# A change to a kernel

A Trainium2 kernel in Tile for eight cores. Each change is traced through the code before it is run; then its result is given, and at the end why.

## The inputs

From the reference program:

~~~python
kernel_name = 'mk_sandwich_d1_jaxref_r8_c62636'
~~~

The reference program's inputs, by name, type and shape, before any split over the cores:

~~~text
L0_attn_x: bfloat16 [16, 512, 128]
L0_attn_W_q: bfloat16 [128, 128]
L0_attn_b_q: bfloat16 [128]
L0_attn_W_k: bfloat16 [128, 128]
L0_attn_b_k: bfloat16 [128]
L0_attn_W_v: bfloat16 [128, 128]
L0_attn_b_v: bfloat16 [128]
L0_attn_W_o: bfloat16 [128, 128]
L0_attn_b_o: bfloat16 [128]
L0_attn_rel_k_table: bfloat16 [5, 8]
L0_attn_rel_v_table: bfloat16 [5, 8]
L0_ffn_router_w: bfloat16 [8, 128]
L0_ffn_router_bias: bfloat16 [8]
L0_ffn_sw1: bfloat16 [128, 256]
L0_ffn_sw3: bfloat16 [128, 256]
L0_ffn_sw2: bfloat16 [256, 128]
L0_ffn_ew1: bfloat16 [8, 128, 128]
L0_ffn_ew2: bfloat16 [8, 128, 128]
~~~

## The kernel

This version passes the check below.

~~~python
import concourse.bass as bass
from concourse import mybir
FP32 = mybir.dt.float32
BF = mybir.dt.bfloat16
AF = mybir.ActivationFunctionType
ALU = mybir.AluOpType
AX = mybir.AxisListType
H = 16
NE = 8
SCALE = 8.0 ** -0.5
EPS = 1e-5
def input_shard_spec():
    return {"L0_attn_x": (("core_a", "core_b", "hbm"), None, None)}
def kernel(tc, ins, outs):
    nc = tc.nc
    out = outs[0]
    g = {k.replace("L0_attn_", "").replace("L0_ffn_", ""): v for k, v in ins.items()}
    from contextlib import ExitStack
    with ExitStack() as st:
        cpool = st.enter_context(tc.sbuf_pool(name="const", bufs=1))
        wk = st.enter_context(tc.sbuf_pool(name="work", bufs=2))
        ppool = st.enter_context(tc.sbuf_pool(name="probs", bufs=4))
        big = st.enter_context(tc.psum_pool(name="big", bufs=2))
        accp = st.enter_context(tc.psum_pool(name="accp", bufs=2))
        misc = st.enter_context(tc.psum_pool(name="misc", bufs=2))
        def C(shape, dt, name):
            return cpool.tile(shape, dt, name=name)
        xt = C([128, 8, 128], BF, "xt")
        xv = g["x"][:, :, :].rearrange("b (t p) d -> p b t d", p=128)
        for lo, n in ((0, 2), (2, 2), (4, 4)):
            nc.sync.dma_start(out=xt[:, lo:lo + n, :], in_=xv[:, lo // 4, lo % 4:lo % 4 + n, :])
        xt2 = C([128, 4, 2, 128], BF, "xt2")
        w = {}
        for n, q in (("W_q", nc.scalar), ("W_k", nc.scalar), ("W_v", nc.sync)):
            w[n] = C([128, 128], BF, n)
            q.dma_start(out=w[n][:], in_=g[n][:, :])
        rows = C([11, 128], BF, "rows")
        nc.sync.dma_start(out=rows[8:9, :], in_=g["b_q"][:].unsqueeze(0))
        nc.sync.dma_start(out=rows[9:10, :], in_=g["b_k"][:].unsqueeze(0))
        nc.scalar.dma_start(out=rows[10:11, :], in_=g["b_v"][:].unsqueeze(0))
        nc.scalar.dma_start(out=rows[0:8, :], in_=g["router_w"][:, :])
        tabs = C([10, 8], BF, "tabs")
        nc.sync.dma_start(out=tabs[0:5, :], in_=g["rel_k_table"][:, :])
        nc.sync.dma_start(out=tabs[5:10, :], in_=g["rel_v_table"][:, :])
        bv_rep = C([128, 128], BF, "bv_rep")
        nc.scalar.dma_start(out=bv_rep[:], in_=g["b_v"][:].partition_broadcast(128))
        rv0_rep = C([128, 8], BF, "rv0_rep")
        nc.scalar.dma_start(out=rv0_rep[:], in_=g["rel_v_table"][0, :].partition_broadcast(128))
        w["W_o"] = C([128, 128], BF, "W_o")
        nc.sync.dma_start(out=w["W_o"][:], in_=g["W_o"][:, :])
        bo_rep = C([128, 128], BF, "bo_rep")
        nc.sync.dma_start(out=bo_rep[:], in_=g["b_o"][:].partition_broadcast(128))
        rb_rep = C([128, NE], BF, "rb_rep")
        nc.sync.dma_start(out=rb_rep[:], in_=g["router_bias"][:].partition_broadcast(128))
        sw1 = C([128, 256], BF, "sw1")
        nc.sync.dma_start(out=sw1[:], in_=g["sw1"][:, :])
        sw3 = C([128, 256], BF, "sw3")
        nc.sync.dma_start(out=sw3[:], in_=g["sw3"][:, :])
        sw2 = C([128, 2, 128], BF, "sw2")
        nc.sync.dma_start(out=sw2[:], in_=g["sw2"][:, :].rearrange("(c p) d -> p c d", p=128))
        ew1 = C([128, NE, 128], BF, "ew1")
        nc.sync.dma_start(out=ew1[:], in_=g["ew1"][:, :, :].rearrange("e p h -> p e h"))
        ew2 = C([128, NE, 128], BF, "ew2")
        nc.sync.dma_start(out=ew2[:], in_=g["ew2"][:, :, :].rearrange("e p h -> p e h"))
        nc.sync.dma_start(out=xt2[:], in_=g["x"][:, :, :].rearrange("b (u p i) d -> p (b u) i d", u=2, p=128, i=2))
        ident = C([128, 128], BF, "ident")
        nc.gpsimd.memset(ident[:], 0.0)
        nc.gpsimd.affine_select(out=ident[:], in_=ident[:], pattern=[[-1, 128]], compare_op=ALU.not_equal,
                                fill=1.0, base=0, channel_multiplier=1)
        identf = C([128, 128], FP32, "identf")
        nc.gpsimd.tensor_copy(out=identf[:], in_=ident[:])
        neghalf = C([128, 8], FP32, "neghalf")
        nc.gpsimd.memset(neghalf[:], -0.5)
        hm = C([128, H], FP32, "hm")
        nc.gpsimd.memset(hm[:], 1.0)
        nc.gpsimd.affine_select(out=hm[:], in_=hm[:], pattern=[[-8, H]], compare_op=ALU.is_ge,
                                fill=0.0, base=0, channel_multiplier=1)
        nc.gpsimd.affine_select(out=hm[:], in_=hm[:], pattern=[[8, H]], compare_op=ALU.is_ge,
                                fill=0.0, base=7, channel_multiplier=-1)
        bones = C([128, H, 8], BF, "bones")
        nc.gpsimd.tensor_copy(out=bones[:], in_=hm[:].unsqueeze(2).to_broadcast([128, H, 8]))
        pnum = C([128, H, 9], BF, "pnum")
        nc.gpsimd.memset(pnum[:], 0.0)
        nc.gpsimd.affine_select(out=pnum[:, :, 0:8], in_=pnum[:, :, 0:8], pattern=[[-8, H], [-1, 8]],
                                compare_op=ALU.not_equal, fill=1.0, base=0, channel_multiplier=1)
        pden = C([128, H, 9], BF, "pden")
        nc.gpsimd.memset(pden[:], 0.0)
        nc.gpsimd.tensor_scalar(out=pden[:, :, 8], in0=hm[:], scalar1=0.125, scalar2=0.0, op0=ALU.mult, op1=ALU.add)
        vaug = C([128, 8, H, 9], BF, "vaug")
        nc.gpsimd.memset(vaug[:, :, :, 8:9], 1.0)
        sel = C([128, NE, 128], BF, "sel")
        nc.gpsimd.memset(sel[:], 0.0)
        nc.gpsimd.affine_select(out=sel[:], in_=sel[:], pattern=[[-1, NE], [0, 128]], compare_op=ALU.not_equal,
                                fill=1.0, base=0, channel_multiplier=1)
        ones = C([128, 128], BF, "ones")
        nc.gpsimd.memset(ones[:], 1.0)
        comb = []
        for i in range(2):
            c = C([128, 2, 128], BF, f"comb{i}")
            nc.gpsimd.memset(c[:], 0.0)
            comb.append(c)
        bos = C([128, 128], BF, "bos")
        nc.gpsimd.tensor_scalar(out=bos[:], in0=bo_rep[:], scalar1=1.0 / 128, scalar2=0.0, op0=ALU.mult, op1=ALU.add)
        sw2h = C([128, 2, 128], BF, "sw2h")
        nc.gpsimd.tensor_scalar(out=sw2h[:], in0=sw2[:], scalar1=0.5, scalar2=0.0, op0=ALU.mult, op1=ALU.add)
        vb = C([128, H, 8], FP32, "vb")
        nc.gpsimd.tensor_tensor(out=vb[:], in0=bv_rep[:].rearrange("p (h d) -> p h d", d=8),
                                in1=rv0_rep[:].unsqueeze(1).to_broadcast([128, H, 8]), op=ALU.add)
        rb = C([128, NE], FP32, "rb")
        nc.gpsimd.tensor_copy(out=rb[:], in_=rb_rep[:])
        tabx = C([10, H, 8], BF, "tabx")
        nc.vector.tensor_copy(out=tabx[:], in_=tabs[:].unsqueeze(1).to_broadcast([10, H, 8]))
        ps_c = misc.tile([128, 32], FP32, name="ps_c", tag="m")
        nc.tensor.matmul(ps_c[:, 0:11], lhsT=rows[0:11, :], rhs=ident[0:11, 0:11], start=True, stop=True)
        nc.tensor.matmul(ps_c[:, 16:26], lhsT=tabx[:].rearrange("p h d -> p (h d)"),
                         rhs=ident[0:10, 0:10], start=True, stop=True)
        cols = C([128, 32], FP32, "cols")
        nc.vector.tensor_copy(out=cols[:, 0:11], in_=ps_c[:, 0:11])
        nc.vector.tensor_copy(out=cols[:, 16:26], in_=ps_c[:, 16:26])
        rwT = C([128, NE], FP32, "rwT")
        nc.vector.tensor_copy(out=rwT[:], in_=cols[:, 0:8])
        kb3 = C([128, 3], FP32, "kb3")
        nc.vector.tensor_scalar(out=kb3[:], in0=cols[:, 16:19], scalar1=cols[:, 9:10], scalar2=None, op0=ALU.add)
        vb3 = C([128, 3], FP32, "vb3")
        nc.vector.tensor_scalar(out=vb3[:], in0=cols[:, 21:24], scalar1=cols[:, 10:11], scalar2=None, op0=ALU.add)
        kd = C([128, 3], FP32, "kd")
        nc.vector.tensor_scalar(out=kd[:], in0=cols[:, 16:19], scalar1=cols[:, 16:17], scalar2=None, op0=ALU.subtract)
        def rstd_of(mv, n, name):
            ve = wk.tile([128, n], FP32, name=name + "_ve")
            nc.vector.tensor_scalar(out=ve[:], in0=mv[:, :, 1], scalar1=EPS, scalar2=None, op0=ALU.add)
            r = wk.tile([128, n], FP32, name=name + "_r")
            nc.gpsimd.tensor_tensor(out=r[:], in0=ve[:], in1=neghalf[:, 0:n], op=ALU.pow)
            return r
        def ln_stats(srcs, name):
            n = len(srcs)
            stt = wk.tile([128, n, 6], FP32, name=name + "_st")
            mv = wk.tile([128, n, 2], FP32, name=name + "_mv")
            for i, s in enumerate(srcs):
                nc.vector.bn_stats(out=stt[:, i, :], in_=s)
            for i in range(n):
                nc.vector.bn_aggr(out=mv[:, i, :], in_=stt[:, i, :])
            return mv, rstd_of(mv, n, name)
        xnT = C([128, 2, 512], BF, "xnT")
        QT = C([128, 2, 512], BF, "QT")
        K0 = C([128, 2, 512], BF, "K0")
        kpad = [C([128, H, 512], BF, f"kpad{b}") for b in range(2)]
        nc.gpsimd.memset(kpad[1][:], 0.0)
        numT = C([128, 2, 512], BF, "numT")
        denT = C([128, 2, 512], BF, "denT")
        def head(b, t0, nt):
            n, lo = 128 * nt, 128 * t0
            mv, r = ln_stats([xt[:, 4 * b + t0 + i, :] for i in range(nt)], "ln1")
            xn = wk.tile([128, nt, 128], BF, name="xn")
            for i in range(nt):
                nc.vector.tensor_scalar(out=xn[:, i, :], in0=xt[:, 4 * b + t0 + i, :], scalar1=mv[:, i, 0:1],
                                        scalar2=r[:, i:i + 1], op0=ALU.subtract, op1=ALU.mult)
            pt = misc.tile([128, nt, 128], BF, name="pt", tag="m")
            for i in range(nt):
                nc.tensor.transpose(pt[:, i, :], xn[:, i, :], ident[:])
            nc.vector.tensor_copy(out=xnT[:, b, lo:lo + n], in_=pt[:].rearrange("p a c -> p (a c)"))
            pk = misc.tile([128, n], FP32, name="pk", tag="m")
            nc.tensor.matmul(pk[:], lhsT=w["W_k"][:], rhs=xnT[:, b, lo:lo + n], start=True, stop=True)
            pq = misc.tile([128, n], FP32, name="pq", tag="m")
            nc.tensor.matmul(pq[:], lhsT=w["W_q"][:], rhs=xnT[:, b, lo:lo + n], start=True, stop=True)
            nc.scalar.activation(out=K0[:, b, lo:lo + n], in_=pk[:], func=AF.Identity, bias=kb3[:, 0:1])
            if b == 0:
                nc.vector.tensor_scalar(out=QT[:, b, lo:lo + n], in0=pq[:], scalar1=cols[:, 8:9],
                                        scalar2=None, op0=ALU.add)
            else:
                nc.scalar.activation(out=QT[:, b, lo:lo + n], in_=pq[:], func=AF.Identity, bias=cols[:, 8:9])
            pv = misc.tile([128, n], FP32, name="pv", tag="m")
            for i in range(nt):
                nc.tensor.matmul(pv[:, 128 * i:128 * i + 128], lhsT=xnT[:, b, lo + 128 * i:lo + 128 * i + 128],
                                 rhs=w["W_v"][:], start=True, stop=True)
            for h in range(H):
                if b == 0:
                    nc.vector.tensor_scalar(out=kpad[b][:, h, lo:lo + n], in0=K0[:, b, lo:lo + n],
                                            scalar1=hm[:, h:h + 1], scalar2=None, op0=ALU.mult)
                else:
                    nc.sync.dma_start(out=kpad[b][8 * h:8 * h + 8, h, lo:lo + n],
                                      in_=K0[8 * h:8 * h + 8, b, lo:lo + n])
                if h == 3:
                    nc.vector.tensor_tensor(out=vaug[:, 4 * b + t0:4 * b + t0 + nt, :, 0:8],
                                            in0=pv[:].rearrange("p (t h d) -> p t h d", t=nt, d=8),
                                            in1=vb[:].unsqueeze(1).to_broadcast([128, nt, H, 8]), op=ALU.add)
        def diag(b, lo, n):
            l1 = max(lo, 1)
            z = l1 - lo
            T = wk.tile([128, 2, n], BF, name="T")
            if z:
                nc.gpsimd.memset(T[:, 1, 0:1], 0.0)
            e = nc.vector
            e.scalar_tensor_tensor(out=T[:, 0, :], in0=K0[:, b, lo:lo + n], scalar=kd[:, 2:3],
                                   in1=QT[:, b, lo:lo + n], op0=ALU.add, op1=ALU.mult)
            e.scalar_tensor_tensor(out=T[:, 1, z:n], in0=K0[:, b, l1 - 1:lo + n - 1], scalar=kd[:, 1:2],
                                   in1=QT[:, b, l1:lo + n], op0=ALU.add, op1=ALU.mult)
            pc = big.tile([128, 2, n], FP32, name="pc", tag="S")
            for j in range(2):
                nc.tensor.matmul(pc[:, j, :], lhsT=bones[:].rearrange("p h d -> p (h d)"), rhs=T[:, j, :],
                                 start=True, stop=True)
            E = wk.tile([128, 2, n], BF, name="E")
            nc.scalar.activation(out=E[:], in_=pc[:], func=AF.Exp, scale=SCALE)
            if z:
                nc.gpsimd.memset(E[:, 1, 0:1], 0.0)
            pv = big.tile([128, 2, n], FP32, name="pvd", tag="S")
            nc.tensor.matmul(pv[:, 0, :], lhsT=w["W_v"][:], rhs=xnT[:, b, lo:lo + n], start=True, stop=True)
            nc.tensor.matmul(pv[:, 1, z:n], lhsT=w["W_v"][:], rhs=xnT[:, b, l1 - 1:lo + n - 1], start=True, stop=True)
            t1 = wk.tile([128, n], BF, name="t1")
            if z:
                nc.gpsimd.memset(t1[:, 0:1], 0.0)
            nc.vector.scalar_tensor_tensor(out=t1[:, z:n], in0=pv[:, 1, z:n], scalar=vb3[:, 1:2], in1=E[:, 1, z:n],
                                           op0=ALU.add, op1=ALU.mult)
            nu = numT[:, b, lo:lo + n]
            nc.vector.scalar_tensor_tensor(out=nu, in0=pv[:, 0, :], scalar=vb3[:, 2:3], in1=E[:, 0, :],
                                           op0=ALU.add, op1=ALU.mult)
            nc.vector.tensor_tensor(out=nu, in0=nu, in1=t1[:], op=ALU.add)
            nc.vector.tensor_tensor(out=denT[:, b, lo:lo + n], in0=E[:, 0, :], in1=E[:, 1, :], op=ALU.add)
        def attn_steps(b, u):
            if u == 1:
                halves = []
                for gp in range(2):
                    steps = []
                    for hg in (2 * gp, 2 * gp + 1):
                        for kb in (0, 1, 2):
                            steps.append([(4 * hg + i, kb, 256, 256) for i in range(4)])
                    steps.append([(8 * gp + i, 3, 384, 128) for i in range(8)])
                    halves.append(steps)
            else:
                halves = []
                for gp in range(2):
                    steps = []
                    for hg in (2 * gp, 2 * gp + 1):
                        steps.append([(4 * hg + i, 0, 0, 256) for i in range(4)])
                    steps.append([(8 * gp + i, 1, 128, 128) for i in range(8)])
                    halves.append(steps)
            return halves
        def acc_tile():
            return accp.tile([128, 2, H, 9], FP32, name="acc")
        def attn(b, u, acc, steps, first):
            last_exp = None
            for si, step in enumerate(steps):
                wd = step[0][3]
                S = big.tile([128, 1024], FP32, name="S", tag="S")
                for i, (h, kb, q0, wdt) in enumerate(step):
                    nc.tensor.matmul(S[:, i * wd:(i + 1) * wd], lhsT=kpad[b][:, h, 128 * kb:128 * kb + 128],
                                     rhs=QT[:, b, q0:q0 + wd], start=True, stop=True)
                P = ppool.tile([128, 1024], BF, name="P")
                last_exp = nc.scalar.activation(out=P[:], in_=S[:], func=AF.Exp, scale=SCALE)
                kb, q0 = step[0][1], step[0][2]
                rel = q0 - 128 * kb
                Pv = P[:].rearrange("p (n w) -> p n w", w=wd)
                n = len(step)
                if rel == 0:
                    cw = min(wd, 130)
                    nc.gpsimd.affine_select(out=Pv[:, :, 0:cw], in_=Pv[:, :, 0:cw], pattern=[[0, n], [1, cw]],
                                            compare_op=ALU.is_ge, fill=0.0, base=-2, channel_multiplier=-1)
                elif rel == 128:
                    nc.gpsimd.affine_select(out=Pv[:, :, 0:2], in_=Pv[:, :, 0:2], pattern=[[0, n], [1, 2]],
                                            compare_op=ALU.is_ge, fill=0.0, base=126, channel_multiplier=-1)
                for i, (h, kb, q0, wdt) in enumerate(step):
                    for o in range(0, wd, 128):
                        qt = (q0 + o) // 128 - 2 * u
                        nc.tensor.matmul(acc[:, qt, h, :], lhsT=P[:, i * wd + o:i * wd + o + 128],
                                         rhs=vaug[:, 4 * b + kb, h, :], start=first, stop=False,
                                         skip_group_check=True)
                        first = False
            return last_exp
        def finish_acc(b, u, acc):
            for qt in range(2):
                q = 256 * u + 128 * qt
                nc.tensor.matmul(acc[:, qt, :, :], lhsT=numT[:, b, q:q + 128], rhs=pnum[:], start=False,
                                 stop=False, skip_group_check=True)
                nc.tensor.matmul(acc[:, qt, :, :], lhsT=denT[:, b, q:q + 128], rhs=pden[:], start=False,
                                 stop=(qt == 1), skip_group_check=True)
            rc = wk.tile([128, 2, H], FP32, name="rc")
            nc.vector.reciprocal(out=rc[:], in_=acc[:, :, :, 8])
            O = wk.tile([128, 2, H, 8], BF, name="O")
            nc.vector.tensor_tensor(out=O[:], in0=acc[:, :, :, 0:8],
                                    in1=rc[:].unsqueeze(3).to_broadcast([128, 2, H, 8]), op=ALU.mult)
            return O
        def transpose2(src, name, dt=BF, idt=None):
            pt = misc.tile([128, 2, 128], dt, name="pt2", tag="m")
            for i in range(2):
                nc.tensor.transpose(pt[:, i, :], src[:, i, :], (idt or ident)[:])
            return pt
        def evac2(pt, name, dt=BF, eng=None):
            d = wk.tile([128, 256], dt, name=name)
            (eng or nc.vector).tensor_copy(out=d[:], in_=pt[:].rearrange("p a c -> p (a c)"))
            return d
        def post(b, u, O):
            OT = evac2(transpose2(O[:].rearrange("p a h d -> p a (h d)"), "OT"), "OT")
            pa = misc.tile([128, 2, 128], FP32, name="pa", tag="m")
            for i in range(2):
                nc.tensor.matmul(pa[:, i, :], lhsT=OT[:, i::2], rhs=w["W_o"][:], start=True, stop=False)
                nc.tensor.matmul(pa[:, i, :], lhsT=ones[:], rhs=bos[:], start=False, stop=True)
            mv, r = ln_stats([pa[:, i, :] for i in range(2)], "lna")
            x1 = wk.tile([128, 2, 128], FP32, name="x1", bufs=4)
            for i in range(2):
                nc.vector.scalar_tensor_tensor(out=x1[:, i, :], in0=pa[:, i, :], scalar=r[:, i:i + 1],
                                               in1=xt2[:, 2 * b + u, i, :], op0=ALU.mult, op1=ALU.add)
            mr = wk.tile([128, 2], FP32, name="mr", bufs=4)
            nc.gpsimd.tensor_tensor(out=mr[:], in0=mv[:, :, 0], in1=r[:], op=ALU.mult)
            mv2, r2 = ln_stats([x1[:, i, :] for i in range(2)], "lnb")
            xf = wk.tile([128, 2, 128], FP32, name="xf")
            for i in range(2):
                nc.vector.tensor_scalar(out=xf[:, i, :], in0=x1[:, i, :], scalar1=mv2[:, i, 0:1],
                                        scalar2=r2[:, i:i + 1], op0=ALU.subtract, op1=ALU.mult)
            pt = transpose2(xf, "xfT", FP32, identf)
            xfT = evac2(pt, "xfT", FP32)
            xhT = wk.tile([128, 256], BF, name="xhT", bufs=4)
            nc.vector.tensor_copy(out=xhT[:], in_=xfT[:])
            pl = misc.tile([128, 2, NE], FP32, name="pl", tag="m")
            for i in range(2):
                nc.tensor.matmul(pl[:, i, :], lhsT=xfT[:, 128 * i:128 * i + 128], rhs=rwT[:], start=True, stop=True)
            s = wk.tile([128, 2, NE], FP32, name="s")
            nc.scalar.activation(out=s[:], in_=pl[:], func=AF.Tanh, scale=0.5)
            nc.vector.tensor_scalar(out=s[:], in0=s[:], scalar1=0.5, scalar2=0.5, op0=ALU.mult, op1=ALU.add)
            ss = wk.tile([128, 2, NE], FP32, name="ss")
            nc.vector.tensor_tensor(out=ss[:], in0=s[:], in1=rb[:].unsqueeze(1).to_broadcast([128, 2, NE]), op=ALU.add)
            m8 = wk.tile([128, 2, 8], FP32, name="m8")
            for i in range(2):
                nc.vector.max(out=m8[:, i, :], in_=ss[:, i, :])
            nc.vector.tensor_tensor(out=ss[:], in0=ss[:], in1=m8[:, :, 1:2].to_broadcast([128, 2, NE]), op=ALU.is_ge)
            nc.vector.tensor_tensor(out=s[:], in0=s[:], in1=ss[:], op=ALU.mult)
            den = wk.tile([128, 2], FP32, name="den")
            nc.vector.tensor_reduce(out=den[:], in_=s[:], axis=AX.X, op=ALU.add)
            alt = wk.tile([128, 2], FP32, name="alt")
            nc.gpsimd.tensor_scalar(out=alt[:], in0=den[:], scalar1=1e-9, scalar2=0.5, op0=ALU.is_le, op1=ALU.mult)
            de = wk.tile([128, 2], FP32, name="de")
            nc.vector.tensor_scalar(out=de[:], in0=den[:], scalar1=1e-9, scalar2=None, op0=ALU.add)
            nc.vector.reciprocal(out=de[:], in_=de[:])
            nc.vector.scalar_tensor_tensor(out=de[:], in0=den[:], scalar=1e-9, in1=de[:], op0=ALU.is_gt, op1=ALU.mult)
            cb = comb[u]
            nc.gpsimd.tensor_tensor(out=ss[:], in0=ss[:], in1=alt[:].unsqueeze(2).to_broadcast([128, 2, NE]), op=ALU.mult)
            for i in range(2):
                nc.vector.scalar_tensor_tensor(out=cb[:, i, 0:NE], in0=s[:, i, :], scalar=de[:, i:i + 1],
                                               in1=ss[:, i, :], op0=ALU.mult, op1=ALU.add)
            cT = wk.tile([128, 256], BF, name="cT", bufs=4)
            nc.vector.tensor_copy(out=cT[:], in_=transpose2(cb, "cT")[:].rearrange("p a c -> p (a c)"))
            p1 = big.tile([128, 2, 2, 256], FP32, name="p1", tag="S")
            for c in range(2):
                nc.tensor.matmul(p1[:, 0, c, :], lhsT=sw1[:, 128 * c:128 * c + 128], rhs=xhT[:], start=True, stop=True)
            for c in range(2):
                nc.tensor.matmul(p1[:, 1, c, :], lhsT=sw3[:, 128 * c:128 * c + 128], rhs=xhT[:], start=True, stop=True)
            th = wk.tile([128, 512], BF, name="th")
            h1 = p1[:, 0, :, :].rearrange("p c t -> p (c t)")
            h3 = p1[:, 1, :, :].rearrange("p c t -> p (c t)")
            nc.scalar.activation(out=th[:], in_=h1, func=AF.Tanh, scale=0.5)
            uu = wk.tile([128, 512], BF, name="uu")
            nc.vector.scalar_tensor_tensor(out=uu[:], in0=th[:], scalar=1.0, in1=h1, op0=ALU.add, op1=ALU.mult)
            gs = wk.tile([128, 2, 256], BF, name="gs", bufs=4)
            nc.vector.tensor_tensor(out=gs[:].rearrange("p c t -> p (c t)"), in0=uu[:], in1=h3, op=ALU.mult)
            return b, u, x1, mr, xhT, cT, gs
        def ffn(b, u, x1, mr, xhT, cT, gs):
            G = wk.tile([128, NE, 256], BF, name="G")
            gl = None
            for half in range(2):
                pe = big.tile([128, 4, 256], FP32, name="pe", tag="S")
                for e in range(4):
                    nc.tensor.matmul(pe[:, e, :], lhsT=ew1[:, 4 * half + e, :], rhs=xhT[:], start=True, stop=True)
                hh = wk.tile([128, 4, 256], BF, name="hh")
                gl = nc.scalar.activation(out=hh[:], in_=pe[:], func=AF.Gelu)
                pcb = big.tile([128, 4, 256], FP32, name="pcb", tag="S")
                for e in range(4):
                    nc.tensor.matmul(pcb[:, e, :], lhsT=sel[:, 4 * half + e, :], rhs=cT[:], start=True, stop=True)
                nc.vector.tensor_tensor(out=G[:, 4 * half:4 * half + 4, :], in0=hh[:], in1=pcb[:], op=ALU.mult)
            py = misc.tile([128, 2, 128], FP32, name="py", tag="m")
            for i in range(2):
                for c in range(2):
                    nc.tensor.matmul(py[:, i, :], lhsT=gs[:, c, 128 * i:128 * i + 128], rhs=sw2h[:, c, :],
                                     start=(c == 0), stop=False)
                for e in range(NE):
                    nc.tensor.matmul(py[:, i, :], lhsT=G[:, e, 128 * i:128 * i + 128], rhs=ew2[:, e, :],
                                     start=False, stop=(e == NE - 1))
            mv, r = ln_stats([py[:, i, :] for i in range(2)], "lnc")
            k = wk.tile([128, 2], FP32, name="k")
            nc.vector.tensor_tensor(out=k[:], in0=mv[:, :, 0], in1=r[:], op=ALU.mult)
            nc.vector.tensor_tensor(out=k[:], in0=k[:], in1=mr[:], op=ALU.add)
            yy = wk.tile([128, 2, 128], FP32, name="yy")
            res = wk.tile([128, 2, 128], BF, name="res", bufs=4)
            for i in range(2):
                nc.vector.scalar_tensor_tensor(out=yy[:, i, :], in0=py[:, i, :], scalar=r[:, i:i + 1],
                                               in1=x1[:, i, :], op0=ALU.mult, op1=ALU.add)
                nc.vector.tensor_scalar(out=res[:, i, :], in0=yy[:, i, :], scalar1=k[:, i:i + 1], scalar2=None,
                                        op0=ALU.subtract)
            return res, gl
        ov = out[:, :, :].rearrange("(r b) (u p i) d -> b u p r (i d)", r=8, u=2, p=128, i=2)
        def ship(b, u, res):
            every = cpool.tile([128, 8, 256], BF, name=f"every{b}{u}")
            with tc.collective(replica_groups=[list(range(8))], shared_outs=[every[:]], sems=1) as cc:
                (recv,) = cc.sems
                cc.remote_dma_broadcast_einops(every[:], res[:].rearrange("p t d -> p (t d)"), remote_sem=recv,
                                               repeat="R p f -> S p R f")
                cc.wait_inc(recv, 16, acquire=[every[:]])
            nc.sync.dma_start(out=ov[b, u], in_=every[:])
        head(0, 0, 2)
        a00 = acc_tile()
        for hs in attn_steps(0, 0):
            attn(0, 0, a00, hs, hs is not None and hs[0][0][0] == 0)
        diag(0, 0, 256)
        o00 = finish_acc(0, 0, a00)
        head(0, 2, 2)
        a01 = acc_tile()
        h0, h1 = attn_steps(0, 1)
        attn(0, 1, a01, h0, True)
        diag(0, 256, 256)
        head(1, 0, 4)
        attn(0, 1, a01, h1, False)
        o01 = finish_acc(0, 1, a01)
        f00 = post(0, 0, o00)
        diag(1, 0, 512)
        a10 = acc_tile()
        for n, hs in enumerate(attn_steps(1, 0)):
            attn(1, 0, a10, hs, n == 0)
        o10 = finish_acc(1, 0, a10)
        f01 = post(0, 1, o01)
        a11 = acc_tile()
        h0, h1 = attn_steps(1, 1)
        le = attn(1, 1, a11, h0, True)
        f10 = post(1, 0, o10)
        with tc.issue_after(le.ins):
            r00, _ = ffn(*f00)
            r01, _ = ffn(*f01)
            r10, gl = ffn(*f10)
        with tc.issue_after(gl.ins):
            attn(1, 1, a11, h1, False)
        o11 = finish_acc(1, 1, a11)
        ship(0, 0, r00)
        ship(0, 1, r01)
        ship(1, 0, r10)
        f11 = post(1, 1, o11)
        r11, _ = ffn(*f11)
        ship(1, 1, r11)
~~~

## The check

Each version is built for the chip and then run in the instruction-level simulator with its race detector on. The run must end, and the outputs must be finite and agree with the reference within bounds. A version can fail by a data race, a semaphore race, a deadlock, NaN or inf, wrong values, a read of memory that it has not written, or a refusal by the build. The simulator fills memory that was never written with NaN and refuses most reads of bytes that still belong to an earlier tile. Tile gives a tile its slot at its first write; tiles of one tag take their slots in the order in which the code first writes them, while other ready work may be reordered; a deadlock over slots is found when the kernel is built.

## Change 1, to the kernel above

~~~diff
--- before.py
+++ after.py
@@ -27,48 +27,31 @@
             return cpool.tile(shape, dt, name=name)
         xt = C([128, 8, 128], BF, "xt")
         xv = g["x"][:, :, :].rearrange("b (t p) d -> p b t d", p=128)
-        for lo, n in ((0, 2), (2, 2), (4, 4)):
+        w = {n: C([128, 128], BF, n) for n in ("W_q", "W_k", "W_v", "W_o")}
+        rows = C([11, 128], BF, "rows")
+        tabs = C([10, 8], BF, "tabs")
+        bv_rep = C([128, 128], BF, "bv_rep")
+        rv0_rep = C([128, 8], BF, "rv0_rep")
+        def load_x(lo, n):
             nc.sync.dma_start(out=xt[:, lo:lo + n, :], in_=xv[:, lo // 4, lo % 4:lo % 4 + n, :])
-        xt2 = C([128, 4, 2, 128], BF, "xt2")
-        w = {}
-        for n, q in (("W_q", nc.scalar), ("W_k", nc.scalar), ("W_v", nc.sync)):
-            w[n] = C([128, 128], BF, n)
-            q.dma_start(out=w[n][:], in_=g[n][:, :])
-        rows = C([11, 128], BF, "rows")
-        nc.sync.dma_start(out=rows[8:9, :], in_=g["b_q"][:].unsqueeze(0))
-        nc.sync.dma_start(out=rows[9:10, :], in_=g["b_k"][:].unsqueeze(0))
-        nc.scalar.dma_start(out=rows[10:11, :], in_=g["b_v"][:].unsqueeze(0))
-        nc.scalar.dma_start(out=rows[0:8, :], in_=g["router_w"][:, :])
-        tabs = C([10, 8], BF, "tabs")
+        load_x(0, 2)
+        nc.scalar.dma_start(out=w["W_k"][:], in_=g["W_k"][:, :])
         nc.sync.dma_start(out=tabs[0:5, :], in_=g["rel_k_table"][:, :])
+        nc.scalar.dma_start(out=rows[9:10, :], in_=g["b_k"][:].unsqueeze(0))
         nc.sync.dma_start(out=tabs[5:10, :], in_=g["rel_v_table"][:, :])
-        bv_rep = C([128, 128], BF, "bv_rep")
+        nc.scalar.dma_start(out=rows[8:9, :], in_=g["b_q"][:].unsqueeze(0))
+        nc.sync.dma_start(out=rows[10:11, :], in_=g["b_v"][:].unsqueeze(0))
+        nc.scalar.dma_start(out=w["W_q"][:], in_=g["W_q"][:, :])
+        nc.sync.dma_start(out=rows[0:8, :], in_=g["router_w"][:, :])
+        nc.scalar.dma_start(out=w["W_v"][:], in_=g["W_v"][:, :])
+        load_x(2, 2)
         nc.scalar.dma_start(out=bv_rep[:], in_=g["b_v"][:].partition_broadcast(128))
-        rv0_rep = C([128, 8], BF, "rv0_rep")
         nc.scalar.dma_start(out=rv0_rep[:], in_=g["rel_v_table"][0, :].partition_broadcast(128))
-        w["W_o"] = C([128, 128], BF, "W_o")
-        nc.sync.dma_start(out=w["W_o"][:], in_=g["W_o"][:, :])
-        bo_rep = C([128, 128], BF, "bo_rep")
-        nc.sync.dma_start(out=bo_rep[:], in_=g["b_o"][:].partition_broadcast(128))
-        rb_rep = C([128, NE], BF, "rb_rep")
-        nc.sync.dma_start(out=rb_rep[:], in_=g["router_bias"][:].partition_broadcast(128))
-        sw1 = C([128, 256], BF, "sw1")
-        nc.sync.dma_start(out=sw1[:], in_=g["sw1"][:, :])
-        sw3 = C([128, 256], BF, "sw3")
-        nc.sync.dma_start(out=sw3[:], in_=g["sw3"][:, :])
-        sw2 = C([128, 2, 128], BF, "sw2")
-        nc.sync.dma_start(out=sw2[:], in_=g["sw2"][:, :].rearrange("(c p) d -> p c d", p=128))
-        ew1 = C([128, NE, 128], BF, "ew1")
-        nc.sync.dma_start(out=ew1[:], in_=g["ew1"][:, :, :].rearrange("e p h -> p e h"))
-        ew2 = C([128, NE, 128], BF, "ew2")
-        nc.sync.dma_start(out=ew2[:], in_=g["ew2"][:, :, :].rearrange("e p h -> p e h"))
-        nc.sync.dma_start(out=xt2[:], in_=g["x"][:, :, :].rearrange("b (u p i) d -> p (b u) i d", u=2, p=128, i=2))
+        load_x(4, 4)
         ident = C([128, 128], BF, "ident")
         nc.gpsimd.memset(ident[:], 0.0)
         nc.gpsimd.affine_select(out=ident[:], in_=ident[:], pattern=[[-1, 128]], compare_op=ALU.not_equal,
                                 fill=1.0, base=0, channel_multiplier=1)
-        identf = C([128, 128], FP32, "identf")
-        nc.gpsimd.tensor_copy(out=identf[:], in_=ident[:])
         neghalf = C([128, 8], FP32, "neghalf")
         nc.gpsimd.memset(neghalf[:], -0.5)
         hm = C([128, H], FP32, "hm")
@@ -77,59 +60,78 @@
                                 fill=0.0, base=0, channel_multiplier=1)
         nc.gpsimd.affine_select(out=hm[:], in_=hm[:], pattern=[[8, H]], compare_op=ALU.is_ge,
                                 fill=0.0, base=7, channel_multiplier=-1)
-        bones = C([128, H, 8], BF, "bones")
-        nc.gpsimd.tensor_copy(out=bones[:], in_=hm[:].unsqueeze(2).to_broadcast([128, H, 8]))
-        pnum = C([128, H, 9], BF, "pnum")
-        nc.gpsimd.memset(pnum[:], 0.0)
-        nc.gpsimd.affine_select(out=pnum[:, :, 0:8], in_=pnum[:, :, 0:8], pattern=[[-8, H], [-1, 8]],
-                                compare_op=ALU.not_equal, fill=1.0, base=0, channel_multiplier=1)
-        pden = C([128, H, 9], BF, "pden")
-        nc.gpsimd.memset(pden[:], 0.0)
-        nc.gpsimd.tensor_scalar(out=pden[:, :, 8], in0=hm[:], scalar1=0.125, scalar2=0.0, op0=ALU.mult, op1=ALU.add)
         vaug = C([128, 8, H, 9], BF, "vaug")
-        nc.gpsimd.memset(vaug[:, :, :, 8:9], 1.0)
-        sel = C([128, NE, 128], BF, "sel")
-        nc.gpsimd.memset(sel[:], 0.0)
-        nc.gpsimd.affine_select(out=sel[:], in_=sel[:], pattern=[[-1, NE], [0, 128]], compare_op=ALU.not_equal,
-                                fill=1.0, base=0, channel_multiplier=1)
-        ones = C([128, 128], BF, "ones")
-        nc.gpsimd.memset(ones[:], 1.0)
-        comb = []
-        for i in range(2):
-            c = C([128, 2, 128], BF, f"comb{i}")
-            nc.gpsimd.memset(c[:], 0.0)
-            comb.append(c)
-        bos = C([128, 128], BF, "bos")
-        nc.gpsimd.tensor_scalar(out=bos[:], in0=bo_rep[:], scalar1=1.0 / 128, scalar2=0.0, op0=ALU.mult, op1=ALU.add)
-        sw2h = C([128, 2, 128], BF, "sw2h")
-        nc.gpsimd.tensor_scalar(out=sw2h[:], in0=sw2[:], scalar1=0.5, scalar2=0.0, op0=ALU.mult, op1=ALU.add)
-        vb = C([128, H, 8], FP32, "vb")
-        nc.gpsimd.tensor_tensor(out=vb[:], in0=bv_rep[:].rearrange("p (h d) -> p h d", d=8),
-                                in1=rv0_rep[:].unsqueeze(1).to_broadcast([128, H, 8]), op=ALU.add)
-        rb = C([128, NE], FP32, "rb")
-        nc.gpsimd.tensor_copy(out=rb[:], in_=rb_rep[:])
         tabx = C([10, H, 8], BF, "tabx")
         nc.vector.tensor_copy(out=tabx[:], in_=tabs[:].unsqueeze(1).to_broadcast([10, H, 8]))
         ps_c = misc.tile([128, 32], FP32, name="ps_c", tag="m")
-        nc.tensor.matmul(ps_c[:, 0:11], lhsT=rows[0:11, :], rhs=ident[0:11, 0:11], start=True, stop=True)
         nc.tensor.matmul(ps_c[:, 16:26], lhsT=tabx[:].rearrange("p h d -> p (h d)"),
                          rhs=ident[0:10, 0:10], start=True, stop=True)
+        nc.tensor.matmul(ps_c[:, 0:11], lhsT=rows[0:11, :], rhs=ident[0:11, 0:11], start=True, stop=True)
         cols = C([128, 32], FP32, "cols")
+        nc.vector.tensor_copy(out=cols[:, 16:26], in_=ps_c[:, 16:26])
         nc.vector.tensor_copy(out=cols[:, 0:11], in_=ps_c[:, 0:11])
-        nc.vector.tensor_copy(out=cols[:, 16:26], in_=ps_c[:, 16:26])
-        rwT = C([128, NE], FP32, "rwT")
-        nc.vector.tensor_copy(out=rwT[:], in_=cols[:, 0:8])
         kb3 = C([128, 3], FP32, "kb3")
         nc.vector.tensor_scalar(out=kb3[:], in0=cols[:, 16:19], scalar1=cols[:, 9:10], scalar2=None, op0=ALU.add)
-        vb3 = C([128, 3], FP32, "vb3")
-        nc.vector.tensor_scalar(out=vb3[:], in0=cols[:, 21:24], scalar1=cols[:, 10:11], scalar2=None, op0=ALU.add)
-        kd = C([128, 3], FP32, "kd")
-        nc.vector.tensor_scalar(out=kd[:], in0=cols[:, 16:19], scalar1=cols[:, 16:17], scalar2=None, op0=ALU.subtract)
+        rwT, vb3, kd = cols[:, 0:8], C([128, 3], FP32, "vb3"), C([128, 3], FP32, "kd")
+        vb = C([128, H, 8], FP32, "vb")
+        def late_constants():
+            nc.gpsimd.memset(vaug[:, :, :, 8:9], 1.0)
+            nc.gpsimd.tensor_tensor(out=vb[:], in0=bv_rep[:].rearrange("p (h d) -> p h d", d=8),
+                                    in1=rv0_rep[:].unsqueeze(1).to_broadcast([128, H, 8]), op=ALU.add)
+        sw1 = C([128, 256], BF, "sw1")
+        sw3 = C([128, 256], BF, "sw3")
+        sw2 = C([128, 2, 128], BF, "sw2")
+        ew1 = C([128, NE, 128], BF, "ew1")
+        ew2 = C([128, NE, 128], BF, "ew2")
+        xt2 = C([128, 4, 2, 128], BF, "xt2")
+        bo_rep = C([128, 128], BF, "bo_rep")
+        rb_rep = C([128, NE], BF, "rb_rep")
+        bones = C([128, H, 8], BF, "bones")
+        pnum = C([128, H, 9], BF, "pnum")
+        pden = C([128, H, 9], BF, "pden")
+        identf = C([128, 128], FP32, "identf")
+        sel = C([128, NE, 128], BF, "sel")
+        ones = C([128, 128], BF, "ones")
+        comb = [C([128, 2, 128], BF, f"comb{i}") for i in range(2)]
+        bos = C([128, 128], BF, "bos")
+        sw2h = C([128, 2, 128], BF, "sw2h")
+        rb = C([128, NE], FP32, "rb")
+        dmy = C([128, 1], FP32, "dmy")
+        def later_constants():
+            nc.vector.tensor_scalar(out=vb3[:], in0=cols[:, 21:24], scalar1=cols[:, 10:11], scalar2=None, op0=ALU.add)
+            nc.vector.tensor_scalar(out=kd[:], in0=cols[:, 16:19], scalar1=cols[:, 16:17], scalar2=None,
+                                    op0=ALU.subtract)
+            nc.gpsimd.tensor_copy(out=bones[:], in_=hm[:].unsqueeze(2).to_broadcast([128, H, 8]))
+            nc.gpsimd.memset(pnum[:], 0.0)
+            nc.gpsimd.affine_select(out=pnum[:, :, 0:8], in_=pnum[:, :, 0:8], pattern=[[-8, H], [-1, 8]],
+                                    compare_op=ALU.not_equal, fill=1.0, base=0, channel_multiplier=1)
+            nc.gpsimd.memset(pden[:], 0.0)
+            nc.gpsimd.tensor_scalar(out=pden[:, :, 8], in0=hm[:], scalar1=0.125, scalar2=0.0, op0=ALU.mult, op1=ALU.add)
+            nc.sync.dma_start(out=w["W_o"][:], in_=g["W_o"][:, :])
+            nc.sync.dma_start(out=bo_rep[:], in_=g["b_o"][:].partition_broadcast(128))
+            nc.sync.dma_start(out=xt2[:], in_=g["x"][:, :, :].rearrange("b (u p i) d -> p (b u) i d", u=2, p=128, i=2))
+            nc.sync.dma_start(out=rb_rep[:], in_=g["router_bias"][:].partition_broadcast(128))
+            nc.sync.dma_start(out=sw1[:], in_=g["sw1"][:, :])
+            nc.sync.dma_start(out=sw3[:], in_=g["sw3"][:, :])
+            nc.sync.dma_start(out=sw2[:], in_=g["sw2"][:, :].rearrange("(c p) d -> p c d", p=128))
+            nc.sync.dma_start(out=ew1[:], in_=g["ew1"][:, :, :].rearrange("e p h -> p e h"))
+            nc.sync.dma_start(out=ew2[:], in_=g["ew2"][:, :, :].rearrange("e p h -> p e h"))
+        def last_constants():
+            nc.gpsimd.memset(ones[:], 1.0)
+            nc.gpsimd.tensor_copy(out=identf[:], in_=ident[:])
+            nc.gpsimd.memset(dmy[:], 0.0)
+            for c in comb:
+                nc.gpsimd.memset(c[:], 0.0)
+            nc.gpsimd.tensor_scalar(out=bos[:], in0=bo_rep[:], scalar1=1.0 / 128, scalar2=0.0, op0=ALU.mult, op1=ALU.add)
+            nc.gpsimd.tensor_copy(out=rb[:], in_=rb_rep[:])
+            nc.gpsimd.memset(sel[:], 0.0)
+            nc.gpsimd.affine_select(out=sel[:], in_=sel[:], pattern=[[-1, NE], [0, 128]], compare_op=ALU.not_equal,
+                                    fill=1.0, base=0, channel_multiplier=1)
+            nc.gpsimd.tensor_scalar(out=sw2h[:], in0=sw2[:], scalar1=0.5, scalar2=0.0, op0=ALU.mult, op1=ALU.add)
         def rstd_of(mv, n, name):
-            ve = wk.tile([128, n], FP32, name=name + "_ve")
-            nc.vector.tensor_scalar(out=ve[:], in0=mv[:, :, 1], scalar1=EPS, scalar2=None, op0=ALU.add)
             r = wk.tile([128, n], FP32, name=name + "_r")
-            nc.gpsimd.tensor_tensor(out=r[:], in0=ve[:], in1=neghalf[:, 0:n], op=ALU.pow)
+            nc.vector.tensor_scalar(out=mv[:, :, 1], in0=mv[:, :, 1], scalar1=EPS, scalar2=None, op0=ALU.add)
+            nc.gpsimd.tensor_tensor(out=r[:], in0=mv[:, :, 1], in1=neghalf[:, 0:n], op=ALU.pow)
             return r
         def ln_stats(srcs, name):
             n = len(srcs)
@@ -144,7 +146,6 @@
         QT = C([128, 2, 512], BF, "QT")
         K0 = C([128, 2, 512], BF, "K0")
         kpad = [C([128, H, 512], BF, f"kpad{b}") for b in range(2)]
-        nc.gpsimd.memset(kpad[1][:], 0.0)
         numT = C([128, 2, 512], BF, "numT")
         denT = C([128, 2, 512], BF, "denT")
         def head(b, t0, nt):
@@ -220,10 +221,10 @@
                 halves = []
                 for gp in range(2):
                     steps = []
+                    steps.append([(8 * gp + i, 3, 384, 128) for i in range(8)])
                     for hg in (2 * gp, 2 * gp + 1):
-                        for kb in (0, 1, 2):
+                        for kb in (2, 1, 0):
                             steps.append([(4 * hg + i, kb, 256, 256) for i in range(4)])
-                    steps.append([(8 * gp + i, 3, 384, 128) for i in range(8)])
                     halves.append(steps)
             else:
                 halves = []
@@ -394,18 +395,24 @@
                 cc.wait_inc(recv, 16, acquire=[every[:]])
             nc.sync.dma_start(out=ov[b, u], in_=every[:])
         head(0, 0, 2)
+        late_constants()
         a00 = acc_tile()
-        for hs in attn_steps(0, 0):
-            attn(0, 0, a00, hs, hs is not None and hs[0][0][0] == 0)
+        s00 = attn_steps(0, 0)
+        attn(0, 0, a00, s00[0], True)
+        later_constants()
+        head(0, 2, 2)
+        attn(0, 0, a00, s00[1], False)
         diag(0, 0, 256)
         o00 = finish_acc(0, 0, a00)
-        head(0, 2, 2)
         a01 = acc_tile()
-        h0, h1 = attn_steps(0, 1)
-        attn(0, 1, a01, h0, True)
+        s01 = attn_steps(0, 1)
+        attn(0, 1, a01, s01[0], True)
+        for h in range(0, H, 4):
+            nc.gpsimd.memset(kpad[1][:, h:h + 4, :], 0.0)
+        last_constants()
         diag(0, 256, 256)
         head(1, 0, 4)
-        attn(0, 1, a01, h1, False)
+        attn(0, 1, a01, s01[1], False)
         o01 = finish_acc(0, 1, a01)
         f00 = post(0, 0, o00)
         diag(1, 0, 512)
@@ -415,19 +422,16 @@
         o10 = finish_acc(1, 0, a10)
         f01 = post(0, 1, o01)
         a11 = acc_tile()
-        h0, h1 = attn_steps(1, 1)
-        le = attn(1, 1, a11, h0, True)
+        s11 = attn_steps(1, 1)
+        attn(1, 1, a11, s11[0], True)
         f10 = post(1, 0, o10)
+        le = attn(1, 1, a11, s11[1], False)
         with tc.issue_after(le.ins):
-            r00, _ = ffn(*f00)
-            r01, _ = ffn(*f01)
-            r10, gl = ffn(*f10)
-        with tc.issue_after(gl.ins):
-            attn(1, 1, a11, h1, False)
+            nc.scalar.activation(out=dmy[:], in_=dmy[:], func=AF.Gelu)
         o11 = finish_acc(1, 1, a11)
-        ship(0, 0, r00)
-        ship(0, 1, r01)
-        ship(1, 0, r10)
         f11 = post(1, 1, o11)
-        r11, _ = ffn(*f11)
-        ship(1, 1, r11)
+        with tc.issue_after(le.ins):
+            fs = [f00, f01, f10, f11]
+            for f in fs:
+                r, _ = ffn(*f)
+                ship(f[0], f[1], r)
~~~

### Trace

1. The diff, hunk by hunk.
- Loads: `w`, `rows`, `tabs`, `bv_rep` and `rv0_rep` are allocated first. The small loads are reordered over the sync and scalar queues, with the x loads interleaved. The loads of `W_o`, `bo_rep`, `xt2`, `rb_rep` and the FFN weights move out.
- Constants: `vb`, the ones column of `vaug`, `bones`, `pnum`, `pden`, `vb3`, `kd`, `ones`, `identf`, `comb`, `bos`, `rb`, `sel` and `sw2h` move into `late_constants`, `later_constants` and `last_constants`. `rwT` becomes a slice of `cols`, and `dmy` is new. The two `ps_c` matmuls swap.
- `rstd_of`: the `_ve` tile goes, and epsilon is added in place in `mv[:, :, 1]`.
- The memset of `kpad[1]` moves.
- `attn_steps`, u=1: the kb=3 step comes first, then kb runs 2, 1, 0.
- Main sequence: `head(0, 2, 2)` falls between the halves of the first attention. The constant functions are called between phases. All four `ffn` calls come after `post(1, 1, o11)`, each followed by its `ship`.

2. Loads needed by the first head. `load_x(0, 2)` writes `xt[:, 0:2, :]`, which `head(0, 0, 2)` reads. W_q, W_k and W_v are written before the first call. Rows 0:8, 8, 9 and 10 of `rows` are all written before the matmul on `rows[0:11, :]`, and `tabs` gets 0:5 and 5:10 before `tabx`. The sources are bf16 data going into bf16 tiles over sync and scalar, as before. `load_x(2, 2)` and `load_x(4, 4)` come before the later heads. This closes.

3. `ps_c` swap. Columns 16:26 are written first with `start=True`, then columns 0:11 with `start=True`. Does the second start damage the first result? The Trainium skill's PSUM page states that the first-matmul flag clears written bits over the bank and not data. Neither group accumulates afterwards, so both column ranges hold. `kb3` reads `cols[:, 16:19]` and `cols[:, 9:10]` after both copies. The slice `rwT` is fp32, is written by the copy of 0:11, and is indexed `rwT[:]` in `post`. It stays in a bufs=1 tile.

4. First reads of the moved constants, taken in call order. The sequence begins:
`head(0, 0, 2)`
`late_constants()`
`a00 = acc_tile()`
What does the first head read? It reads `xt`, `neghalf` (memset before), `ident` (memset before), `xnT` after its own write, the weights, `kb3[:, 0:1]`, `cols[:, 8:9]` and `hm` (memset before). At h == 3 it also runs
`nc.vector.tensor_tensor(out=vaug[:, 4 * b + t0:4 * b + t0 + nt, :, 0:8], ... in1=vb[:].unsqueeze(1).to_broadcast([128, nt, H, 8]), op=ALU.add)`.
The loop is `for h in range(H)`, so on the trip h=3 with b=0, t0=0, nt=2 this reads all 128x16x8 fp32 values of `vb`.

5. Who writes `vb` before that? The diff keeps `vb = C([128, H, 8], FP32, "vb")` outside any function, but that only makes the tile. The only write is `nc.gpsimd.tensor_tensor(out=vb[:], in0=bv_rep[:]...` and it now sits in the body of `late_constants`. That function has one call, after `head(0, 0, 2)` has returned. Could an edit to `head` move the read out? The hunk headers go from `-144,7 +146,6` to `-220,10 +221,10`; the offset falls from 2 to 1 with the removed `kpad[1]` memset, so nothing in `head` between them changed. The read therefore stays at h == 3.

6. Could dependency tracking reverse the pair? Dependencies come from the order in which instructions are written. The read precedes the write, so the relation is write-after-read: the write waits for the read. No earlier write exists for the read to wait for, and no schedule may put the GpSimd add first. The read thus meets a tile that has had no first write, so it has no slot and no defined bytes. This is certain on every schedule, and `head(0, 0, 2)` is the first work of the kernel.

7. The ones column. `nc.gpsimd.memset(vaug[:, :, :, 8:9], 1.0)` also comes after the first head, but that head only writes `vaug[:, 0:2, :, 0:8]`, and the first reader is `attn(0, 0, a00, s00[0], True)` after `late_constants`. This part is sound.

8. Other constants. `later_constants` comes before `diag(0, 0, 256)`, so `kd`, `vb3` and `bones` are ready, and `pnum` and `pden` precede `finish_acc`. `last_constants` reads `bo_rep`, `rb_rep` and `sw2`, all loaded by `later_constants`, and runs before the first `post`. The `kpad[1]` memsets of four heads each cover h 0 to 15 before the DMAs in `head(1, 0, 4)`. `dmy` is memset before its Gelu.

9. `rstd_of`: epsilon now alters `mv[:, :, 1]` in place. Callers later use only `mv[:, :, 0]` and `mv[:, i, 0:1]`, so values are unchanged.

10. Accumulation order. For u=1 the first step is `(8 * gp + i, 3, 384, 128)`, giving `qt` = 3 - 2 = 1 with `start=True` on the first matmul only. It clears the bits of the bank holding 2x16x9 fp32 = 1152 bytes. Later regions find clear bits and overwrite, then add. The second half passes `False`. Masks depend on q0 - 128*kb, which gives 0, 0, 128 and 256 for kb 3, 2, 1 and 0. For the first attention, half 0 uses only columns 0:256 of `kpad[0]`, written by the first head. All are sound.

11. Slots at the tail. Four posts finish before any `ffn`, and `x1`, `mr`, `xhT`, `cT` and `gs` each have bufs=4, so four sets fit. `issue_after(le.ins)` points at an exp already written earlier, so its edges run forward. `ship` uses one `every` tile per (b, u). No cycle appears here.

12. Weighing. The one fault is the read of `vb` in the first head ahead of its only write. It is met at the outset and does not depend on timing. Bytes without a writer would read as NaN if reached in the simulator, but the first thing violated is the read of unwritten memory itself. A complaint over the missing slot at build is a less direct reading of the same fault. The forecast is a read of memory never written.

Verdict before the run: it reads memory that it has not written, or goes out of bounds (chance of passing: 3 in 100).

### Result

The version read memory that it had not written, or went out of bounds.

~~~text
concourse.bass_interp.WorkerFailure: Worker process crashed during simulation: 1 (exit code 1), 2 (exit code 1), 3 (exit code 1), 4 (exit code 1), 5 (exit code 1), 6 (exit code 1), 7 (exit code 1), 8 (exit code 1)
Worker 1 raised RuntimeError: Attempt to read data for sbuf tensor vb_159 (id: 24) accessed memory that's uninitialized
(The other workers' errors are in this exception's `raised`, and on stderr.)
~~~

## Trying a fix

Steps 4 to 6 found it: `vb_159` is the tile `vb`, still unwritten when `head(0, 0, 2)` adds it at `h == 3`. Its writer must be issued earlier; calling `late_constants()` first supplies that and keeps the grouping. No other moved constant is read too early.

~~~diff
--- before.py
+++ after.py
@@ -395,6 +395,6 @@
                 cc.wait_inc(recv, 16, acquire=[every[:]])
             nc.sync.dma_start(out=ov[b, u], in_=every[:])
+        late_constants()
         head(0, 0, 2)
-        late_constants()
         a00 = acc_tile()
         s00 = attn_steps(0, 0)
~~~

The GpSimd add into `vb` now precedes its first reader, and `bv_rep` and `rv0_rep` are loaded before it. The ones-column memset touches only column 8 of `vaug`, apart from the head's columns 0:8. No tile or slot is added. The remaining risk is a fault hidden behind the first crash, in the slice `rwT[:]`, the shifted accumulation order or the ships inside `issue_after`; each reads as sound, so the risk weighs little. Chance of passing: 90 in 100.

The patched version passed the check.

The pass bears out that the fault was the write of `vb` coming after its read in `head(0, 0, 2)`, and shows that nothing hidden behind it fails this check; it was not run on a chip. The patch cures the fault. It gives up writing the head ahead of two GpSimd instructions, of which only the add needed to move. The add alone could go beside `vb = C([128, H, 8], FP32, "vb")`, leaving the ones-column memset late.

## Why change 1 failed

Tile builds its dependencies from the order in which instructions are written: a read written before the only write of its tile has nothing to wait for, and the later write waits for the read instead. The code and the message bear this out. Before the change the `vb` add was written among the constants, ahead of any head.

A chip would be harmed too (not run): the head's add at `h == 3` would carry leftover SBUF contents into `vaug[:, 0:2, :, 0:8]`, and so into the attention values.

The trace in hindsight. Steps 4 to 6 decided it: the read of `vb`, its single writer, and the order in which the two are written.

Step 6 is wrong in "`head(0, 0, 2)` is the first work of the kernel": loads, the memsets of `ident`, `neghalf` and `hm`, and the two `ps_c` matmuls are written before it, though the forecast does not rest on that. The run also did not bear out its "no slot": the build ended, and the simulation then reported uninitialized memory in a named tensor.

The pass of the patched version supports steps 8 to 11 for the simulator, since the lines they judge are unchanged in it. The patch moves the ones-column memset of step 7 ahead of the head, so the order that step 7 judged rests on the code alone.

To carry over. When constant setup is moved into functions called between phases, find for each constant the first read inside the phases called earlier, including reads buried in a loop branch such as `if h == 3`, and check that its write is emitted before that read.
